# A change to a kernel

A Trainium2 kernel in Tile for eight cores. Each change is traced through the code before it is run; then its result is given, and at the end why.

## The inputs

From the reference program:

~~~python
kernel_name = 'mk_xattn_ffn_d1_seqx_r2_6991c6'
~~~

The reference program's inputs, by name, type and shape, before any split over the cores:

~~~text
x: bfloat16 [4, 1024, 512]
ctx_1024: bfloat16 [4, 1024, 512]
L0_xattn_Wq: bfloat16 [512, 512]
L0_xattn_bq: bfloat16 [512]
L0_xattn_Wk: bfloat16 [512, 512]
L0_xattn_bk: bfloat16 [512]
L0_xattn_Wv: bfloat16 [512, 512]
L0_xattn_bv: bfloat16 [512]
L0_xattn_Wo: bfloat16 [512, 512]
L0_xattn_bo: bfloat16 [512]
L0_ffn_clip_x: bfloat16 [1]
L0_ffn_clip_down: bfloat16 [1]
L0_ffn_w_gate: bfloat16 [1408, 512]
L0_ffn_w_up: bfloat16 [1408, 512]
L0_ffn_w_down: bfloat16 [512, 1408]
~~~

## The kernel

This version passes the check below.

~~~python
import ml_dtypes
import numpy as np
import concourse.bass as bass
import concourse.tile as tile
from concourse import mybir
from concourse.libnrt import (
    PhysicalAddress,
    get_dma_mask_from_physical,
    logical_to_physical_core_id,
)
F32 = mybir.dt.float32
BF16 = mybir.dt.bfloat16
I8 = mybir.dt.int8
ALU = mybir.AluOpType
ACTF = mybir.ActivationFunctionType
AX = mybir.AxisListType
I32 = mybir.dt.int32
BIG = 1.0e25
ENG = mybir.EngineType
D = 512
H = 16
DH = 32
SCALE = DH ** -0.5
NI = 11
NPBF = ml_dtypes.bfloat16
def input_shard_spec():
    b = ("core_a", "core_b")
    e = ("core_a", "core_b", "hbm")
    return {
        "x": (b, None, None),
        "ctx_1024": (b, None, None),
        "L0_ffn_w_down": (e, None),
    }
def kernel(tc, ins, outs):
    nc = tc.nc
    out = outs[0]
    x, ctx = ins["x"], ins["ctx_1024"]
    group = [list(range(8))]
    def core_target(arm, rank):
        base = arm.logical - arm.logical % 8
        phys = logical_to_physical_core_id(base + rank, arm.node_id_4, trn_type="TRN2")
        pa = PhysicalAddress.from_phys(phys, node_id=arm.node_id_4)
        mask = get_dma_mask_from_physical(int(arm) % 128, phys)
        return pa, mask
    pid = nc.partition_id()
    par = pid % 2
    from contextlib import ExitStack
    with ExitStack() as es:
        sb = es.enter_context(tc.sbuf_pool(name="sb", bufs=1))
        dr = None
        def T(shape, dt, name, **kw):
            return sb.tile(shape, dt, name=name, **kw)
        kT_own = T([128, 4, 512], BF16, "kT_own")
        kT_par = T([128, 4, 512], BF16, "kT_par")
        v_own = T([128, 4, H, DH + 1], BF16, "v_own")
        v_par = T([128, 4, H, DH + 1], BF16, "v_par")
        wgu_all = T([128, 8, 3, 4, 128], BF16, "wgu_all")
        wd_all = T([128, 8, NI, 64], BF16, "wd_all")
        mx1_all = T([1, 8, 1], F32, "mx1_all")
        mx2_all = T([1, 8, 1], F32, "mx2_all")
        outg = [T([128, 8, 512], BF16, f"outg{t}") for t in range(4)]
        chunks = [(0, 0, 256), (0, 256, 512), (1, 0, 256), (1, 256, 512), (2, 0, 256), (2, 256, 512), (3, 0, 256), (3, 256, 512)]
        cc = es.enter_context(
            tc.collective(
                replica_groups=group,
                shared_outs=[kT_par[:], v_par[:], wgu_all[:], wd_all[:], mx1_all[:], mx2_all[:]]
                + [o[:] for o in outg],
                sems=7 + len(chunks),
            )
        )
        s_k0, s_k1, s_v, s_wgu, s_wd, s_m1, s_m2, *s_out = cc.sems
        c_in = T([128, 4, D], BF16, "c_in")
        x_in = T([128, 4, D], BF16, "x_in")
        cv = ctx[0].rearrange("(s p h) d -> h p s d", h=2, p=128)
        xv = x[0].rearrange("(s p h) d -> h p s d", h=2, p=128)
        wts = {}
        def load_w(n, eng):
            w = T([128, 4, D], BF16, n, tag=n)
            eng.dma_start(out=w[:], in_=ins["L0_xattn_" + n][:, :].rearrange("(k p) n -> p k n", p=128))
            wts[n] = w
        id_d = nc.inline_tensor(np.eye(128, dtype=np.float32).astype(NPBF), name="id_tab")
        warm = T([128, 512], BF16, "warm")
        nc.vector.memset(warm[:], 0.0)
        with tc.manual_schedule(engines={ENG.SP, ENG.Activation}):
            idf_d = nc.inline_tensor(np.eye(128, dtype=np.float32), name="idf_tab")
            ident = T([128, 128], BF16, "ident")
            for arm in tc.SwitchCoreId([ENG.SP, ENG.Activation], n=512):
                hh = arm.logical % 2
                for src, dst in ((xv, x_in), (cv, c_in)):
                    for q0, eng in ((0, nc.sync), (2, nc.scalar)):
                        eng.dma_start(out=dst[:, q0 : q0 + 2], in_=src[hh, :, q0 : q0 + 2])
                    if src is xv:
                        nc.sync.dma_start(out=ident[:], in_=id_d[:, :])
            load_w("Wk", nc.scalar)
            bqT = T([128, 4], BF16, "bqT")
            bkT = T([128, 4], BF16, "bkT")
            nc.sync.dma_start(out=bkT[:], in_=ins["L0_xattn_bk"][:].rearrange("(g p) -> p g", p=128))
            nc.sync.dma_start(out=bqT[:], in_=ins["L0_xattn_bq"][:].rearrange("(g p) -> p g", p=128))
            load_w("Wq", nc.sync)
            load_w("Wv", nc.sync)
            bv_b = T([128, D], BF16, "bv_b")
            bo_b = T([128, D], BF16, "bo_b")
            nc.sync.dma_start(out=bv_b[:], in_=ins["L0_xattn_bv"][:].unsqueeze(0).broadcast_to([128, D]))
            wg_in = T([128, 3, D], BF16, "wg_in")
            wd_in = T([64, 128 * NI], BF16, "wd_in")
            for arm in tc.SwitchCoreId([ENG.SP], n=512):
                rk = arm.logical % 8
                r6 = rk % 6
                for m, n, r0 in ((0, "L0_ffn_w_gate", 128 * rk), (1, "L0_ffn_w_up", 128 * rk),
                                 (2, "L0_ffn_w_gate" if r6 < 3 else "L0_ffn_w_up", 1024 + 128 * (r6 % 3))):
                    nc.sync.dma_start(out=wg_in[:, m], in_=ins[n][r0 : r0 + 128, :])
            nc.sync.dma_start(out=wd_in[:], in_=ins["L0_ffn_w_down"][:, :])
            load_w("Wo", nc.sync)
            nc.sync.dma_start(out=bo_b[:], in_=ins["L0_xattn_bo"][:].unsqueeze(0).broadcast_to([128, D]))
            clipv = T([128, 2], BF16, "clipv")
            nc.sync.dma_start(out=clipv[:, 0:1], in_=ins["L0_ffn_clip_x"][:].unsqueeze(0).broadcast_to([128, 1]))
            nc.sync.dma_start(out=clipv[:, 1:2], in_=ins["L0_ffn_clip_down"][:].unsqueeze(0).broadcast_to([128, 1]))
            mk = np.zeros((2, 128, 2, 128), np.float32)
            for hh in range(2):
                for ti, kh in enumerate((hh, 1 - hh)):
                    kk = kh + 2 * np.arange(128)[:, None]
                    qq = hh + 2 * np.arange(128)[None, :]
                    mk[hh, :, ti, :] = (qq >= kk)
            mk_d = nc.inline_tensor(mk.reshape(2, 128, 256).astype(NPBF), name="mk_tab")
            mask = T([128, 2, 128], BF16, "mask")
            nc.sync.dma_start(
                out=mask[:].rearrange("p t q -> p (t q)"),
                in_=mk_d[:, :, :][bass.ds(par, 1)].rearrange("o p q -> (o p) q"),
            )
            identf = T([128, 128], F32, "identf")
            nc.sync.dma_start(out=identf[:], in_=idf_d[:, :])
        ones1 = T([1, 128], F32, "ones1")
        nc.vector.memset(ones1[:], 1.0)
        ones1b = T([1, 128], BF16, "ones1b")
        nc.vector.memset(ones1b[:], 1.0)
        onesp = T([128, 1], F32, "onesp")
        nc.vector.memset(onesp[:], 1.0)
        mhalf = T([128, 4], F32, "mhalf")
        nc.vector.memset(mhalf[:], -0.5)
        psA = ExitStack()
        psS = psA.enter_context(tc.psum_pool(name="psS", bufs=2))
        psN = psA.enter_context(tc.psum_pool(name="psN", bufs=2))
        psP = psA.enter_context(tc.psum_pool(name="psP", bufs=2))
        qp = es.enter_context(tc.sbuf_pool(name="qp", bufs=2))
        frA = ExitStack()
        pb = frA.enter_context(tc.sbuf_pool(name="pb", bufs=8))
        def pp(shape, dt):
            return psP.tile(shape, dt, name="pp", tag="pp")
        nacc = [0]
        def pa(shape, dt):
            nacc[0] += 1
            return pp(shape, dt) if nacc[0] % 2 else psN.tile(shape, dt, name="acc", tag="acc")
        def transp(src_blocks, dst, evac, alloc=None):
            pt = (alloc or pp)([128, 4, 128], BF16)
            for k, s in enumerate(src_blocks):
                nc.tensor.transpose(pt[:, k, :], s, ident[:])
            evac(dst, pt[:])
        def ev_dve(dst, src):
            nc.vector.tensor_copy(out=dst, in_=src)
        def ev_act(dst, src):
            nc.scalar.copy(out=dst, in_=src)
        def partner_send(dst, src, sem):
            for arm in tc.SwitchCoreId([ENG.Pool], n=512):
                r = arm.logical % 8
                pa, msk = core_target(arm, r ^ 1)
                cc.remote_dma(dst, src, remote_sem=sem, pid=pa.pnc, routing_id=pa.rid, dma_engine_mask=msk)
        def ln_rs(mv, rs, t0, nt, pfx):
            ve = T([128, 4], F32, pfx + f"_ve{t0}")
            nc.vector.tensor_scalar(out=ve[:, t0 : t0 + nt], in0=mv[:, t0 : t0 + nt, 1], scalar1=1e-5, scalar2=None, op0=ALU.add)
            nc.gpsimd.tensor_tensor(out=rs[:, t0 : t0 + nt], in0=ve[:, t0 : t0 + nt], in1=mhalf[:, t0 : t0 + nt], op=ALU.pow)
        cT = T([128, 4, 512], BF16, "cT")
        mv1 = T([128, 4, 2], F32, "mv1")
        rs1 = T([128, 4], F32, "rs1")
        st1 = T([128, 4, 6], F32, "st1")
        xn = T([128, 4, D], BF16, "xn")
        xnT = T([128, 4, 512], BF16, "xnT")
        qbd = T([128, 4, H, 128], BF16, "qbd")
        xres = T([128, 4, D], F32, "xres")
        bkf = T([128, 4], F32, "bkf")
        bqf = T([128, 4], F32, "bqf")
        sig = T([128, 2], F32, "sig")
        kTs = (kT_own, kT_par)
        vs = (v_own, v_par)
        rd_all = T([128, 4, H], F32, "rd_all")
        x1 = xres
        st2 = T([128, 4, 6], F32, "st2")
        mv2 = T([128, 4, 2], F32, "mv2")
        rs2 = T([128, 4], F32, "rs2")
        xn2 = T([128, 4, D], BF16, "xn2", tag="Wv")
        xnT2 = T([128, 4, 512], BF16, "xnT2", tag="Wk")
        pm1 = T([128, 5], F32, "pm1")
        def k_proj(m):
            pk = pp([128, 512], F32) if m >= 2 else psS.tile([128, 512], F32, name="sc", tag="sc")
            for k in range(4):
                nc.tensor.matmul(pk[:], lhsT=wts["Wk"][:, k, 128 * m : 128 * m + 128], rhs=cT[:, k, :],
                                 start=(k == 0), stop=(k == 3))
            nc.scalar.activation(out=kT_own[:, m, :], in_=pk[:], func=ACTF.Identity, bias=bkf[:, m : m + 1])
        def k_send(m, sem):
            partner_send(kT_par[:, m : m + 2], kT_own[:, m : m + 2], sem)
            cc.wait_inc(sem, 16, acquire=[kT_par[:, m : m + 2]])
        def q_proj(m):
            pq = pp([128, 512], F32)
            for k in range(4):
                nc.tensor.matmul(pq[:], lhsT=wts["Wq"][:, k, 128 * m : 128 * m + 128], rhs=xnT[:, k, :],
                                 start=(k == 0), stop=(k == 3))
            qT = qp.tile([128, 4, 128], BF16, name="qT", tag="qT")
            nc.scalar.activation(out=qT[:], in_=pq[:].rearrange("p (t q) -> p t q", q=128), func=ACTF.Identity,
                                 bias=bqf[:, m : m + 1])
            for j in range(4):
                r = slice(32 * j, 32 * j + 32)
                nc.vector.tensor_copy(out=qbd[r, :, 4 * m + j, :], in_=qT[r])
        def v_proj(t):
            pv_ = pp([128, 512], F32)
            for k in range(4):
                nc.tensor.matmul(pv_[:], lhsT=cT[:, k, 128 * t : 128 * t + 128], rhs=wts["Wv"][:, k, :],
                                 start=(k == 0), stop=(k == 3))
            nc.vector.tensor_tensor(out=v_own[:, t, :, 0:DH], in0=pv_[:].rearrange("p (h d) -> p h d", d=DH),
                                    in1=bv_b[:].rearrange("p (h d) -> p h d", d=DH), op=ALU.add)
        def v_send():
            partner_send(v_par[:], v_own[:], s_v)
            cc.wait_inc(s_v, 16, acquire=[v_par[:]])
        units = []
        for hf in range(2):
            units += [(s, g, s) for s in range(3) for g in (2 * hf, 2 * hf + 1)]
        units += [(3, g, s) for g in range(4) for s in (3, 0, 1, 2)]
        NU = len(units)
        Ps, accs, a_t = {}, {}, {}
        def scores(i):
            qt, g, seg = units[i]
            sc = psS.tile([128, 2, 4, 128], F32, name="sc", tag="sc")
            for ti in range(2):
                nc.tensor.matmul(sc[:, ti], lhsT=kTs[ti][:, g, 128 * seg : 128 * seg + 128], rhs=qbd[:, qt, 4 * g : 4 * g + 4, :],
                                 start=True, stop=True)
            P = pb.tile([128, 2, 4, 128], BF16, name="P", tag="P")
            nc.scalar.activation(out=P[:], in_=sc[:], func=ACTF.Exp, scale=SCALE)
            if qt == 3 and seg == 3:
                nc.gpsimd.tensor_tensor(out=P[:], in0=P[:], in1=mask[:].unsqueeze(2).broadcast_to([128, 2, 4, 128]), op=ALU.mult)
            Ps[i] = P
        def pv(i):
            P = Ps.pop(i)
            qt, g, seg = units[i]
            first_seg = seg == (3 if qt == 3 else qt)
            last_seg = seg == (2 if qt == 3 else qt)
            hf = g // 2
            if g % 2 == 0 and first_seg:
                accs[0] = psN.tile([128, 8, DH + 1], F32, name="acc", tag="acc")
            acc = accs[0]
            for j in range(4):
                for ti in range(2):
                    nc.tensor.matmul(acc[:, 4 * (g % 2) + j, :], lhsT=P[:, ti, j, :], rhs=vs[ti][:, seg, 4 * g + j, :],
                                     start=(g % 2 == 0 and first_seg and j == 0 and ti == 0), stop=(last_seg and ti == 1),
                                     skip_group_check=True)
            if last_seg and g % 2 == 1:
                if hf == 0:
                    a_t[qt] = pb.tile([128, 512], BF16, name="a_t", tag="a_t", bufs=4)
                rd = rd_all[:, qt, 8 * hf : 8 * hf + 8]
                nc.vector.reciprocal(out=rd, in_=acc[:, :, DH])
                nc.vector.tensor_tensor(out=a_t[qt][:, 256 * hf : 256 * hf + 256].rearrange("p (h d) -> p h d", d=DH),
                                        in0=acc[:, :, 0:DH], in1=rd.unsqueeze(2).broadcast_to([128, 8, DH]), op=ALU.mult)
        aTs, po_ = {}, {}
        def o_a(t, k0=0, k1=4, on_act=False):
            if k0 == 0:
                aTs[t] = pb.tile([128, 4, 128], BF16, name="aT", tag="aT", bufs=4)
            pt = pp([128, 4, 128], BF16)
            for k in range(k0, k1):
                nc.tensor.transpose(pt[:, k, :], a_t[t][:, 128 * k : 128 * k + 128], ident[:])
            (ev_act if on_act else ev_dve)(aTs[t][:, k0:k1], pt[:, k0:k1])
        def o_mm(t, g0, g1, first):
            for g in range(g0, g1):
                nc.tensor.matmul(po_[t][:], lhsT=aTs[t][:, g, :], rhs=wts["Wo"][:, g, :], start=(first and g == 0), stop=(g == 3))
        def o_stats(t, src):
            nc.vector.bn_stats(out=st2[:, t, :], in_=src)
            nc.vector.bn_aggr(out=mv2[:, t, :], in_=st2[:, t, :])
            ln_rs(mv2, rs2, t, 1, "ln2")
        def o_b(t):
            po_[t] = pp([128, 512], F32)
            o_mm(t, 0, 4, True)
            nc.vector.tensor_tensor(out=x1[:, t, :], in0=po_[t][:], in1=xres[:, t, :], op=ALU.add)
            o_stats(t, x1[:, t, :])
        def o_c(t):
            nc.vector.tensor_scalar(out=xn2[:, t, :], in0=x1[:, t, :], scalar1=mv2[:, t, 0:1], scalar2=rs2[:, t : t + 1],
                                    op0=ALU.subtract, op1=ALU.mult)
        def o_m(t):
            nc.vector.tensor_reduce(out=pm1[:, t : t + 1], in_=xn2[:, t, :], axis=AX.X, op=ALU.max, apply_absolute_value=True)
        def o_d(t):
            transp([xn2[:, t, 128 * k : 128 * k + 128] for k in range(4)], xnT2[:, :, 128 * t : 128 * t + 128], ev_dve)
        mxw = T([128, 3], F32, "mxw")
        scw = T([128, 3], F32, "scw")
        inw = T([128, 3], F32, "inw")
        w8 = T([128, 3, D], I8, "w8")
        wq = T([128, 3, D], BF16, "wq")
        own_gu = T([128, 3, 4, 128], BF16, "wgu_own")
        mxd = T([64, 1], F32, "mxd")
        scd = T([64, 1], F32, "scd")
        ind = T([64, 1], F32, "ind")
        wd8 = T([64, 128 * NI], I8, "wd8")
        wdq = T([64, 128 * NI], BF16, "wdq")
        own_d = T([128, NI, 64], BF16, "wd_own")
        def gu_max(m):
            nc.vector.tensor_reduce(out=mxw[:, m : m + 1], in_=wg_in[:, m], axis=AX.X, op=ALU.max, apply_absolute_value=True)
        def gu_scale():
            nc.vector.tensor_scalar(out=scw[:], in0=mxw[:], scalar1=1.0 / 127.0, scalar2=None, op0=ALU.mult)
            nc.vector.reciprocal(out=inw[:], in_=scw[:])
        def gu_quant(m):
            nc.vector.tensor_scalar(out=w8[:, m], in0=wg_in[:, m], scalar1=inw[:, m : m + 1], scalar2=None, op0=ALU.mult)
            nc.vector.tensor_scalar(out=wq[:, m], in0=w8[:, m], scalar1=scw[:, m : m + 1], scalar2=None, op0=ALU.mult)
        def gu_tr(m):
            transp([wq[:, m, 128 * k : 128 * k + 128] for k in range(4)], own_gu[:, m], ev_dve)
        def gu_send():
            inc = cc.remote_dma_broadcast_einops(
                wgu_all[:].rearrange("p r m k c -> p r (m k c)"), own_gu[:].rearrange("p m k c -> p (m k c)"),
                remote_sem=s_wgu, repeat="R p c -> S p R c")
            cc.wait_inc(s_wgu, inc, acquire=[wgu_all[:]])
        def d_max():
            nc.vector.tensor_reduce(out=mxd[:], in_=wd_in[:], axis=AX.X, op=ALU.max, apply_absolute_value=True)
            nc.vector.tensor_scalar(out=scd[:], in0=mxd[:], scalar1=1.0 / 127.0, scalar2=None, op0=ALU.mult)
            nc.vector.reciprocal(out=ind[:], in_=scd[:])
        def d_q8():
            nc.vector.tensor_scalar(out=wd8[:], in0=wd_in[:], scalar1=ind[:], scalar2=None, op0=ALU.mult)
        def d_q():
            nc.vector.tensor_scalar(out=wdq[:], in0=wd8[:], scalar1=scd[:], scalar2=None, op0=ALU.mult)
        def d_tr():
            for t0, n in ((0, 8), (8, 3)):
                pt = pp([128, 8, 64], BF16)
                for i in range(n):
                    t = t0 + i
                    nc.tensor.transpose(pt[:, i, :], wdq[:, 128 * t : 128 * t + 128], ident[0:64, 0:64])
                nc.vector.tensor_copy(out=own_d[:, t0 : t0 + n, :], in_=pt[:, 0:n, :])
        def d_send():
            inc = cc.remote_dma_broadcast_einops(
                wd_all[:].rearrange("p r t c -> p r (t c)"), own_d[:].rearrange("p t c -> p (t c)"),
                remote_sem=s_wd, repeat="R p c -> S p R c")
            cc.wait_inc(s_wd, inc, acquire=[wd_all[:]])
        sg1 = T([1, 2, 128], F32, "sg1")
        def clip_scales():
            nc.scalar.activation(out=sig[:], in_=clipv[:], func=ACTF.Exp, scale=-1.0)
            nc.vector.tensor_scalar(out=sig[:], in0=sig[:], scalar1=1.0, scalar2=None, op0=ALU.add)
            nc.vector.reciprocal(out=sig[:], in_=sig[:])
            nc.vector.tensor_scalar(out=sig[:], in0=sig[:], scalar1=1.0 / 127.0, scalar2=None, op0=ALU.mult)
            for m in range(2):
                nc.gpsimd.tensor_copy(out=sg1[:, m], in_=sig[0:1, m : m + 1].broadcast_to([1, 128]))
        def warm_pe(n):
            pw = pp([128, 512], F32)
            for _ in range(n):
                nc.tensor.matmul(pw[:], lhsT=warm[:, 0:128], rhs=warm[:], start=True, stop=True)
        gmin = T([128, 1], F32, "gmin")
        gsum = T([128, 1], F32, "gsum")
        gok = T([128, 1], F32, "gok")
        unsafe = T([1, 1], I32, "unsafe")
        def guard_flags():
            flat = rd_all[:].rearrange("p t h -> p (t h)")
            nc.vector.tensor_reduce(out=gmin[:], in_=flat, axis=AX.X, op=ALU.min)
            nc.vector.tensor_reduce(out=gsum[:], in_=flat, axis=AX.X, op=ALU.add)
            nc.vector.tensor_scalar(out=gok[:], in0=gmin[:], scalar1=1.0 / BIG, scalar2=None, op0=ALU.is_gt)
            nc.vector.scalar_tensor_tensor(out=gok[:], in0=gsum[:], scalar=BIG, in1=gok[:], op0=ALU.is_lt, op1=ALU.mult)
        def guard_count():
            pc = pp([1, 1], F32)
            nc.tensor.matmul(pc[:], lhsT=onesp[:], rhs=gok[:], start=True, stop=True)
            nc.vector.tensor_scalar(out=unsafe[:], in0=pc[:], scalar1=127.5, scalar2=None, op0=ALU.is_lt)
        def redo_attention():
            mT = pb.tile([128, 2, 128], F32, name="mT", tag="mT", bufs=1)
            pt = pp([128, 2, 128], BF16)
            for ti in range(2):
                nc.tensor.transpose(pt[:, ti, :], mask[:, ti, :], ident[:])
            nc.vector.tensor_scalar(out=mT[:], in0=pt[:], scalar1=1.0, scalar2=1.0e30, op0=ALU.subtract, op1=ALU.mult)
            a_f = pb.tile([128, 4, 512], BF16, name="a_f", tag="a_f", bufs=1)
            with tc.For_i(0, H, 1) as h:
                for qt in range(4):
                    segs = (0, 1, 2, 3) if qt == 3 else (qt,)
                    n = len(segs)
                    ps = psS.tile([128, 4, 2, 128], F32, name="sc", tag="sc")
                    for si, seg in enumerate(segs):
                        for ti in range(2):
                            nc.tensor.matmul(
                                ps[:, si, ti, :],
                                lhsT=qbd[:, qt, bass.ds(h, 1), :].rearrange("p o q -> p (o q)"),
                                rhs=kTs[ti][:, bass.ds(h // 4, 1), 128 * seg : 128 * seg + 128].rearrange("p o q -> p (o q)"),
                                start=True, stop=True)
                    if qt == 3:
                        nc.vector.tensor_tensor(out=ps[:, 3], in0=ps[:, 3], in1=mT[:], op=ALU.add)
                    sm = pb.tile([128, 4], F32, name="sm", tag="sm", bufs=2)
                    nc.vector.tensor_reduce(out=sm[:, 0:1], in_=ps[:, 0:n], axis=AX.XYZ, op=ALU.max)
                    nc.vector.tensor_scalar(out=sm[:, 1:2], in0=sm[:, 0:1], scalar1=-SCALE, scalar2=None, op0=ALU.mult)
                    Pq = pb.tile([128, 4, 2, 128], BF16, name="P", tag="P")
                    nc.scalar.activation(out=Pq[:, 0:n], in_=ps[:, 0:n], func=ACTF.Exp, bias=sm[:, 1:2], scale=SCALE,
                                         accum_out=sm[:, 2:3])
                    nc.vector.reciprocal(out=sm[:, 3:4], in_=sm[:, 2:3])
                    pT = pp([128, 4, 2, 128], BF16)
                    for si in range(n):
                        for ti in range(2):
                            nc.tensor.transpose(pT[:, si, ti, :], Pq[:, si, ti, :], ident[:])
                    PT = pb.tile([128, 4, 2, 128], BF16, name="P", tag="P")
                    nc.vector.tensor_copy(out=PT[:, 0:n], in_=pT[:, 0:n])
                    acc = psN.tile([128, DH], F32, name="acc", tag="acc")
                    for si, seg in enumerate(segs):
                        for ti in range(2):
                            nc.tensor.matmul(acc[:], lhsT=PT[:, si, ti, :],
                                             rhs=vs[ti][:, seg, bass.ds(h, 1), 0:DH].rearrange("p o d -> p (o d)"),
                                             start=(si == 0 and ti == 0), stop=(si == n - 1 and ti == 1))
                    nc.vector.tensor_scalar(out=a_f[:, qt, bass.ds(h * DH, DH)], in0=acc[:], scalar1=sm[:, 3:4], scalar2=None,
                                            op0=ALU.mult)
            with tc.For_i(0, 4, 1) as qv:
                def at(ap):
                    return ap[:, bass.ds(qv, 1)].rearrange("p o d -> p (o d)")
                aT = pb.tile([128, 4, 128], BF16, name="aT", tag="aT", bufs=4)
                transp([a_f[:, bass.ds(qv, 1), 128 * k : 128 * k + 128].rearrange("p o d -> p (o d)") for k in range(4)],
                       aT[:], ev_act)
                po = pp([128, 512], F32)
                nc.tensor.matmul(po[:], lhsT=ident[:], rhs=at(x_in), start=True, stop=False)
                nc.tensor.matmul(po[:], lhsT=ones1b[:], rhs=bo_b[0:1, :], start=False, stop=False)
                for g in range(4):
                    nc.tensor.matmul(po[:], lhsT=aT[:, g, :], rhs=wts["Wo"][:, g, :], start=False, stop=(g == 3))
                nc.scalar.copy(out=at(x1), in_=po[:])
                st = pb.tile([128, 12], F32, name="st", tag="st", bufs=1)
                nc.vector.bn_stats(out=st[:, 0:6], in_=po[:])
                nc.vector.bn_aggr(out=st[:, 6:8], in_=st[:, 0:6])
                nc.vector.tensor_scalar(out=st[:, 8:9], in0=st[:, 7:8], scalar1=1e-5, scalar2=None, op0=ALU.add)
                nc.gpsimd.tensor_tensor(out=st[:, 9:10], in0=st[:, 8:9], in1=mhalf[:, 0:1], op=ALU.pow)
                nc.vector.tensor_scalar(out=at(xn2), in0=po[:], scalar1=st[:, 6:7], scalar2=st[:, 9:10],
                                        op0=ALU.subtract, op1=ALU.mult)
                nc.vector.tensor_reduce(out=pm1[:, bass.ds(qv, 1)], in_=at(xn2), axis=AX.X, op=ALU.max,
                                        apply_absolute_value=True)
                transp([xn2[:, bass.ds(qv, 1), 128 * k : 128 * k + 128].rearrange("p o d -> p (o d)") for k in range(4)],
                       xnT2[:, :, bass.ds(qv * 128, 128)], ev_act)
        with tc.manual_schedule(engines={ENG.PE, ENG.Activation, ENG.DVE, ENG.Pool}):
            warm_pe(14)
            nc.gpsimd.memset(qbd[:, :, 0:4, :], 0.0)
            nc.gpsimd.memset(qbd[:, :, 4:8, :], 0.0)
            nc.gpsimd.memset(v_own[:, :, :, DH : DH + 1], 1.0)
            for t0 in (0, 2):
                for t in range(t0, t0 + 2):
                    nc.vector.bn_stats(out=st1[:, t, :], in_=x_in[:, t, :])
                for t in range(t0, t0 + 2):
                    nc.vector.bn_aggr(out=mv1[:, t, :], in_=st1[:, t, :])
                ln_rs(mv1, rs1, t0, 2, "ln1")
            nc.gpsimd.tensor_copy(out=bkf[:], in_=bkT[:])
            nc.gpsimd.tensor_copy(out=bqf[:], in_=bqT[:])
            def x_norm(t):
                nc.vector.tensor_scalar(out=xn[:, t, :], in0=x_in[:, t, :], scalar1=mv1[:, t, 0:1], scalar2=rs1[:, t : t + 1],
                                        op0=ALU.subtract, op1=ALU.mult)
            def x_tr(t, ev):
                transp([xn[:, t, 128 * k : 128 * k + 128] for k in range(4)], xnT[:, :, 128 * t : 128 * t + 128], ev, pa)
            x_norm(0)
            x_norm(1)
            for t in range(4):
                transp([c_in[:, t, 128 * k : 128 * k + 128] for k in range(4)], cT[:, :, 128 * t : 128 * t + 128],
                       ev_dve if t % 2 else ev_act, pa)
            x_norm(2)
            x_norm(3)
            x_tr(0, ev_act)
            x_tr(1, ev_dve)
            k_proj(0)
            x_tr(2, ev_act)
            x_tr(3, ev_dve)
            k_proj(1)
            k_send(0, s_k0)
            nc.gpsimd.memset(qbd[:, :, 8:12, :], 0.0)
            nc.gpsimd.memset(qbd[:, :, 12:16, :], 0.0)
            q_proj(0)
            q_proj(1)
            def x_res(t):
                nc.gpsimd.tensor_tensor(out=xres[:, t, :], in0=x_in[:, t, :], in1=bo_b[:], op=ALU.add)
            v_proj(0)
            def o_res():
                po = po_[3] = pp([128, 512], F32)
                nc.tensor.matmul(po[:], lhsT=ident[:], rhs=x_in[:, 3, :], start=True, stop=False)
                nc.tensor.matmul(po[:], lhsT=ones1b[:], rhs=bo_b[0:1, :], start=False, stop=False)
                o_mm(3, 0, 2, False)
            after = {
                0: [lambda: v_proj(1), lambda: v_proj(2)],
                1: [lambda: v_proj(3), v_send, lambda: gu_max(0)],
                2: [lambda: k_proj(2), lambda: gu_max(1)],
                3: [lambda: k_proj(3), lambda: k_send(2, s_k1), lambda: gu_max(2), gu_scale, lambda: gu_quant(0),
                    lambda: gu_quant(1)],
                4: [lambda: q_proj(2), lambda: gu_quant(2)],
                5: [lambda: q_proj(3), lambda: x_res(0), lambda: x_res(1), lambda: x_res(2)],
                6: [lambda: gu_tr(0)],
                7: [lambda: gu_tr(1)],
                8: [lambda: gu_tr(2), gu_send, d_max],
                10: [clip_scales, d_q8],
                11: [d_q],
                12: [lambda: o_a(0, on_act=True)],
                13: [d_tr, d_send],
                14: [lambda: o_b(0), lambda: o_a(1, on_act=True)],
                15: [lambda: o_c(0)],
                16: [lambda: o_b(1), lambda: o_a(2, on_act=True), lambda: o_m(0)],
                17: [lambda: o_c(1)],
                18: [lambda: o_b(2), lambda: o_m(1)],
                19: [lambda: o_d(0), lambda: o_c(2)],
                20: [lambda: o_d(1), lambda: o_m(2)],
                22: [lambda: o_d(2)],
                24: [lambda: o_a(3, 0, 2)],
                26: [o_res],
            }
            npv = 0
            for i in range(NU):
                scores(i)
                lag = 99 if i < 6 else 3
                while npv < i - lag + 1:
                    pv(npv)
                    npv += 1
                for f in after.get(i, []):
                    f()
            while npv < NU:
                pv(npv)
                npv += 1
            po = po_[3]
            o_a(3, 2, 4)
            guard_flags()
            warm_pe(2)
            o_mm(3, 2, 4, False)
            loc3 = T([128, 1], F32, "loc3")
            o_stats(3, po[:])
            dx = T([128, 512], F32, "dx", tag="cT")
            dmax = T([128, 1], F32, "dmax")
            loc = T([128, 1], F32, "m1_loc")
            nc.vector.tensor_scalar(out=dx[:], in0=po[:], scalar1=mv2[:, 3, 0:1], scalar2=None, op0=ALU.subtract)
            nc.vector.tensor_reduce(out=dmax[:], in_=dx[:], axis=AX.X, op=ALU.max, apply_absolute_value=True)
            nc.scalar.copy(out=x1[:, 3, :], in_=po[:])
            nc.vector.tensor_reduce(out=loc3[:], in_=pm1[:, 0:3], axis=AX.X, op=ALU.max)
            nc.vector.tensor_scalar(out=loc[:], in0=dmax[:], scalar1=rs2[:, 3:4], scalar2=loc3[:], op0=ALU.mult, op1=ALU.max)
            snd1 = T([1, 1], F32, "snd1")
            def part_max(loc, snd, mk_ps):
                pt = mk_ps([1, 128], F32)
                nc.tensor.transpose(pt[:], loc[:], identf[:])
                nc.vector.tensor_reduce(out=snd[:], in_=pt[:], axis=AX.X, op=ALU.max)
            warm_pe(8)
            part_max(loc, snd1, pp)
            guard_count()
            nc.vector.tensor_scalar(out=xn2[:, 3, :], in0=dx[:], scalar1=rs2[:, 3:4], scalar2=None, op0=ALU.mult)
            transp([xn2[:, 3, 128 * k : 128 * k + 128] for k in range(4)], xnT2[:, :, 384:512], ev_act)
            bad = nc.values_load(unsafe[0:1, 0:1], min_val=0, max_val=1)
            with tc.If(bad > 0):
                redo_attention()
                nc.vector.tensor_reduce(out=loc[:], in_=pm1[:, 0:4], axis=AX.X, op=ALU.max)
                part_max(loc, snd1, pp)
            def exchange(snd, allbuf, sem, pfx, mk_ps, sg1, fill):
                inc = cc.remote_dma_broadcast_einops(allbuf[:], snd[:], remote_sem=sem, repeat="R p c -> S p R c")
                cc.wait_inc(sem, inc, acquire=[allbuf[:]])
                fill()
                pb_ = mk_ps([128, 8], F32)
                nc.tensor.matmul(pb_[:], lhsT=sg1, rhs=allbuf[:].rearrange("p r c -> p (r c)"), start=True, stop=True)
                gm = T([128, 1], F32, pfx + "_gm")
                nc.vector.tensor_reduce(out=gm[:], in_=pb_[:], axis=AX.X, op=ALU.max)
                return gm
            scr = T([128, 1], F32, "scr")
            nc.scalar.activation(out=scr[:], in_=mhalf[:, 0:1], func=ACTF.Silu)
            s1 = exchange(snd1, mx1_all, s_m1, "m1", pp, sg1[:, 0], lambda: warm_pe(8))
            warm_pe(3)
            i1 = T([128, 1], F32, "i1")
            nc.vector.reciprocal(out=i1[:], in_=s1[:])
            xq8 = T([128, 4, 512], I8, "xq8")
            xqT = T([128, 4, 512], BF16, "xqT", tag="Wq")
            for k in (1, 3):
                nc.scalar.activation(out=xq8[:, k], in_=xnT2[:, k], func=ACTF.Copy, scale=i1[:])
            for k in (0, 1, 2, 3):
                if k % 2 == 0:
                    nc.vector.tensor_scalar(out=xq8[:, k], in0=xnT2[:, k], scalar1=i1[:], scalar2=None, op0=ALU.mult)
                nc.vector.tensor_copy(out=xqT[:, k], in_=xq8[:, k])
        psA.close()
        frA.close()
        psB = es.enter_context(tc.psum_pool(name="psB", bufs=1))
        gp = es.enter_context(tc.sbuf_pool(name="gp", bufs=3))
        hT = gp.tile([128, NI, 512], BF16, name="hT", bufs=1)
        pm2 = T([128, NI + 1], F32, "pm2")
        nb = 0
        def bank(shape, name):
            nonlocal nb
            nb += 1
            return psB.tile(shape, F32, name=f"{name}{nb}", tag=f"b{(nb - 1) % 7}")
        def mxbank(shape, dt):
            return psB.tile(shape, dt, name="mx", tag="mx")
        def wtile(m, k, t):
            if t < 8:
                return wgu_all[:, t, m, k, :]
            return wgu_all[:, t - 8 + 3 * m, 2, k, :]
        def ffn_act(t, pg, pu, c0, c1):
            sg = gp.tile([128, 512], F32, name="sg", tag="sg")
            nc.scalar.activation(out=sg[:, c0:c1], in_=pg[:, c0:c1], func=ACTF.Silu, scale=s1[:])
            nc.vector.tensor_tensor(out=hT[:, t, c0:c1], in0=pu[:, c0:c1], in1=sg[:, c0:c1], op=ALU.mult)
            c = t + (1 if c0 else 0)
            nc.vector.tensor_reduce(out=pm2[:, c : c + 1], in_=hT[:, t, c0:c1], axis=AX.X, op=ALU.max, apply_absolute_value=True)
        with tc.manual_schedule(engines={ENG.PE, ENG.Activation, ENG.DVE}):
            for ts in ((0, 1),) + tuple((t,) for t in range(2, NI)):
                banks = {(t, m): bank([128, 512], "pgu") for t in ts for m in range(2)}
                if len(ts) > 1:
                    order = [(k, t, m) for k in range(4) for t in ts for m in range(2)]
                else:
                    order = [(k, t, m) for t in ts for m in range(2) for k in range(4)]
                for c0, c1 in ((0, 256), (256, 512)) if ts[0] == NI - 1 else ((0, 512),):
                    if c0:
                        banks = {(t, m): bank([128, 512], "pgu") for t in ts for m in range(2)}
                    for k, t, m in order:
                        nc.tensor.matmul(banks[t, m][:, c0:c1], lhsT=wtile(m, k, t), rhs=xqT[:, k, c0:c1], start=(k == 0),
                                         stop=(k == 3))
                    for t in ts:
                        ffn_act(t, banks[t, 0], banks[t, 1], c0, c1)
            def warm_b(n):
                pw = mxbank([128, 512], F32)
                for _ in range(n):
                    nc.tensor.matmul(pw[:], lhsT=warm[:, 0:128], rhs=warm[:], start=True, stop=True)
            loc2 = T([128, 1], F32, "loc2")
            snd2 = T([1, 1], F32, "snd2")
            warm_b(4)
            nc.vector.tensor_reduce(out=loc2[:], in_=pm2[:], axis=AX.X, op=ALU.max)
            part_max(loc2, snd2, mxbank)
            u2 = exchange(snd2, mx2_all, s_m2, "m2", mxbank, sg1[:, 1], lambda: warm_b(8))
            warm_b(3)
            s2 = T([128, 1], F32, "s2")
            i2 = T([128, 1], F32, "i2")
            nc.vector.reciprocal(out=i2[:], in_=u2[:])
            nc.vector.tensor_tensor(out=s2[:], in0=u2[:], in1=s1[:], op=ALU.mult)
        h8s, ots = {}, [o[:, 0] for o in outg]
        def quant(q, a, b, on_act):
            qs = slice(128 * q, 128 * q + 128)
            if on_act:
                nc.scalar.activation(out=h8s[q][:, a:b], in_=hT[:, a:b, qs], func=ACTF.Copy, scale=i2[:])
            else:
                nc.vector.tensor_scalar(out=h8s[q][:, a:b], in0=hT[:, a:b, qs], scalar1=i2[:], scalar2=None, op0=ALU.mult)
        def widen(q, a, b):
            qs = slice(128 * q, 128 * q + 128)
            nc.vector.tensor_copy(out=hT[:, a:b, qs], in_=h8s[q][:, a:b])
        with tc.manual_schedule(engines={ENG.PE, ENG.Activation, ENG.DVE}):
            for q in range(4):
                h8s[q] = gp.tile([128, NI, 128], I8, name="h8", tag="h8", bufs=4)
            quant(0, 4, 8, True)
            quant(0, 8, NI, True)
            for q in range(1, 4):
                quant(q, 0, NI, True)
            quant(0, 0, 4, False)
            for a, b in ((0, 4), (4, 8), (8, 10), (10, NI), ):
                widen(0, a, b)
            for ci, (q, n0, n1) in enumerate(chunks):
                pd = bank([128, 512], "pd")
                for t in range(NI):
                    nc.tensor.matmul(pd[:, 0 : n1 - n0], lhsT=hT[:, t, 128 * q : 128 * q + 128], rhs=wd_all[:, n0 // 64 : n1 // 64, t, :],
                                     start=(t == 0), stop=(t == NI - 1))
                if q < 3 and n0 == 0:
                    widen(q + 1, 0, 8)
                    widen(q + 1, 8, 10)
                    widen(q + 1, 10, NI)
                nc.vector.scalar_tensor_tensor(out=ots[q][:, n0:n1], in0=pd[:, 0 : n1 - n0], scalar=s2[:], in1=x1[:, q, n0:n1],
                                               op0=ALU.mult, op1=ALU.add)
        ov = out[:, :, :].rearrange("b (s p h) d -> s p b h d", h=2, p=128)
        for arm in tc.SwitchCoreId([ENG.Pool, ENG.SP], n=512):
            r = arm.logical % 8
            if r:
                pa, msk = core_target(arm, 0)
            for ci, (q, n0, n1) in enumerate(chunks):
                if r == 0:
                    b0 = 0
                    if ci < 2:
                        nc.sync.dma_start(out=ov[q][:, 0, 0, n0:n1], in_=ots[q][:, n0:n1])
                        b0 = 1
                    cc.wait_inc(s_out[ci], 80, acquire=[outg[q][:, 1:8, n0:n1]])
                    if n1 - n0 == 512:
                        nc.sync.dma_start(out=ov[q][:, b0:4].rearrange("p b h d -> p b (h d)"),
                                          in_=outg[q][:, 2 * b0 : 8].rearrange("p (b h) d -> p b (h d)", h=2))
                    else:
                        for h2, bs in ((1, 0), (0, b0)):
                            nc.sync.dma_start(out=ov[q][:, bs:4, h2, n0:n1],
                                              in_=outg[q][:, :, n0:n1].rearrange("p (b h) d -> p b h d", h=2)[:, bs:4, h2])
                else:
                    cc.remote_dma(outg[q][:, r, n0:n1], ots[q][:, n0:n1], remote_sem=s_out[ci], pid=pa.pnc, routing_id=pa.rid,
                                  dma_engine_mask=msk)
~~~

## The check

Each version is built for the chip and then run in the instruction-level simulator with its race detector on. The run must end, and the outputs must be finite and agree with the reference within bounds. A version can fail by a data race, a semaphore race, a deadlock, NaN or inf, wrong values, a read of memory that it has not written, or a refusal by the build. The simulator fills memory that was never written with NaN and refuses most reads of bytes that still belong to an earlier tile. Tile gives a tile its slot at its first write; tiles of one tag take their slots in the order in which the code first writes them, while other ready work may be reordered; a deadlock over slots is found when the kernel is built.

## Change 1, to the kernel above

~~~diff
--- before.py
+++ after.py
@@ -236,27 +236,35 @@
             if qt == 3 and seg == 3:
                 nc.gpsimd.tensor_tensor(out=P[:], in0=P[:], in1=mask[:].unsqueeze(2).broadcast_to([128, 2, 4, 128]), op=ALU.mult)
             Ps[i] = P
-        def pv(i):
+        pv_order = list(range(12))
+        for b in range(12, NU, 4):
+            pv_order += [b + 1, b, b + 2, b + 3]
+        def norm(qt, h0, h1):
+            rd = rd_all[:, qt, h0:h1]
+            o = accs[0][:, h0 % 8 : h0 % 8 + h1 - h0]
+            nc.vector.reciprocal(out=rd, in_=o[:, :, DH])
+            nc.vector.tensor_tensor(out=a_t[qt][:, 32 * h0 : 32 * h1].rearrange("p (h d) -> p h d", d=DH),
+                                    in0=o[:, :, 0:DH], in1=rd.unsqueeze(2).broadcast_to([128, h1 - h0, DH]), op=ALU.mult)
+        def pv(n):
+            i = pv_order[n]
             P = Ps.pop(i)
             qt, g, seg = units[i]
-            first_seg = seg == (3 if qt == 3 else qt)
-            last_seg = seg == (2 if qt == 3 else qt)
-            hf = g // 2
-            if g % 2 == 0 and first_seg:
+            first = qt < 3 or n % 4 == 0
+            last = qt < 3 or n % 4 == 3
+            if g % 2 == 0 and first:
                 accs[0] = psN.tile([128, 8, DH + 1], F32, name="acc", tag="acc")
             acc = accs[0]
             for j in range(4):
                 for ti in range(2):
                     nc.tensor.matmul(acc[:, 4 * (g % 2) + j, :], lhsT=P[:, ti, j, :], rhs=vs[ti][:, seg, 4 * g + j, :],
-                                     start=(g % 2 == 0 and first_seg and j == 0 and ti == 0), stop=(last_seg and ti == 1),
+                                     start=(g % 2 == 0 and first and j == 0 and ti == 0), stop=(last and ti == 1),
                                      skip_group_check=True)
-            if last_seg and g % 2 == 1:
-                if hf == 0:
-                    a_t[qt] = pb.tile([128, 512], BF16, name="a_t", tag="a_t", bufs=4)
-                rd = rd_all[:, qt, 8 * hf : 8 * hf + 8]
-                nc.vector.reciprocal(out=rd, in_=acc[:, :, DH])
-                nc.vector.tensor_tensor(out=a_t[qt][:, 256 * hf : 256 * hf + 256].rearrange("p (h d) -> p h d", d=DH),
-                                        in0=acc[:, :, 0:DH], in1=rd.unsqueeze(2).broadcast_to([128, 8, DH]), op=ALU.mult)
+            if last and g == 1:
+                a_t[qt] = pb.tile([128, 512], BF16, name="a_t", tag="a_t", bufs=4)
+            if last and qt == 3 and g >= 2:
+                norm(3, 4 * g, 4 * g + 4)
+            elif last and g % 2 == 1:
+                norm(qt, 4 * g - 4, 4 * g + 4)
         aTs, po_ = {}, {}
         def o_a(t, k0=0, k1=4, on_act=False):
             if k0 == 0:
@@ -356,6 +364,10 @@
         def guard_count():
             pc = pp([1, 1], F32)
             nc.tensor.matmul(pc[:], lhsT=onesp[:], rhs=gok[:], start=True, stop=True)
+            pcs.append(pc)
+        pcs = []
+        def guard_test():
+            pc = pcs[0]
             nc.vector.tensor_scalar(out=unsafe[:], in0=pc[:], scalar1=127.5, scalar2=None, op0=ALU.is_lt)
         def redo_attention():
             mT = pb.tile([128, 2, 128], F32, name="mT", tag="mT", bufs=1)
@@ -465,7 +477,7 @@
                 po = po_[3] = pp([128, 512], F32)
                 nc.tensor.matmul(po[:], lhsT=ident[:], rhs=x_in[:, 3, :], start=True, stop=False)
                 nc.tensor.matmul(po[:], lhsT=ones1b[:], rhs=bo_b[0:1, :], start=False, stop=False)
-                o_mm(3, 0, 2, False)
+                o_mm(3, 0, 3, False)
             after = {
                 0: [lambda: v_proj(1), lambda: v_proj(2)],
                 1: [lambda: v_proj(3), v_send, lambda: gu_max(0)],
@@ -490,7 +502,7 @@
                 20: [lambda: o_d(1), lambda: o_m(2)],
                 22: [lambda: o_d(2)],
                 24: [lambda: o_a(3, 0, 2)],
-                26: [o_res],
+                27: [o_res],
             }
             npv = 0
             for i in range(NU):
@@ -499,41 +511,45 @@
                 while npv < i - lag + 1:
                     pv(npv)
                     npv += 1
+                    if npv == NU - 3:
+                        after[i] = after.get(i, []) + [lambda: o_a(3, 2, 3)]
                 for f in after.get(i, []):
                     f()
             while npv < NU:
                 pv(npv)
                 npv += 1
             po = po_[3]
-            o_a(3, 2, 4)
+            loc3 = T([128, 1], F32, "loc3")
+            o_a(3, 3, 4)
             guard_flags()
-            warm_pe(2)
-            o_mm(3, 2, 4, False)
-            loc3 = T([128, 1], F32, "loc3")
+            nc.vector.tensor_reduce(out=loc3[:], in_=pm1[:, 0:3], axis=AX.X, op=ALU.max)
+            o_mm(3, 3, 4, False)
+            guard_count()
             o_stats(3, po[:])
+            guard_test()
             dx = T([128, 512], F32, "dx", tag="cT")
             dmax = T([128, 1], F32, "dmax")
             loc = T([128, 1], F32, "m1_loc")
             nc.vector.tensor_scalar(out=dx[:], in0=po[:], scalar1=mv2[:, 3, 0:1], scalar2=None, op0=ALU.subtract)
             nc.vector.tensor_reduce(out=dmax[:], in_=dx[:], axis=AX.X, op=ALU.max, apply_absolute_value=True)
             nc.scalar.copy(out=x1[:, 3, :], in_=po[:])
-            nc.vector.tensor_reduce(out=loc3[:], in_=pm1[:, 0:3], axis=AX.X, op=ALU.max)
             nc.vector.tensor_scalar(out=loc[:], in0=dmax[:], scalar1=rs2[:, 3:4], scalar2=loc3[:], op0=ALU.mult, op1=ALU.max)
             snd1 = T([1, 1], F32, "snd1")
             def part_max(loc, snd, mk_ps):
                 pt = mk_ps([1, 128], F32)
                 nc.tensor.transpose(pt[:], loc[:], identf[:])
                 nc.vector.tensor_reduce(out=snd[:], in_=pt[:], axis=AX.X, op=ALU.max)
-            warm_pe(8)
+            warm_pe(7)
             part_max(loc, snd1, pp)
-            guard_count()
             nc.vector.tensor_scalar(out=xn2[:, 3, :], in0=dx[:], scalar1=rs2[:, 3:4], scalar2=None, op0=ALU.mult)
-            transp([xn2[:, 3, 128 * k : 128 * k + 128] for k in range(4)], xnT2[:, :, 384:512], ev_act)
+            o_d(3)
             bad = nc.values_load(unsafe[0:1, 0:1], min_val=0, max_val=1)
             with tc.If(bad > 0):
                 redo_attention()
                 nc.vector.tensor_reduce(out=loc[:], in_=pm1[:, 0:4], axis=AX.X, op=ALU.max)
-                part_max(loc, snd1, pp)
+                redo = T([1, 1], F32, "redo")
+                part_max(loc, redo, pp)
+                nc.gpsimd.tensor_copy(out=snd1[:], in_=redo[:])
             def exchange(snd, allbuf, sem, pfx, mk_ps, sg1, fill):
                 inc = cc.remote_dma_broadcast_einops(allbuf[:], snd[:], remote_sem=sem, repeat="R p c -> S p R c")
                 cc.wait_inc(sem, inc, acquire=[allbuf[:]])
~~~

### Trace

1. The hunks, in order.
   - a) `pv_order` swaps the first two segments of every qt 3 group. `norm` replaces the inline normalisation, and for qt 3, g >= 2 it runs per 4 heads. Touched: the `acc` bank (psN), `rd_all`, `a_t`, `P` slots.
   - b) `guard_count` is split: the matmul result goes into `pcs`, and `guard_test` reads it (psP tag `pp`).
   - c) `o_res` now ends with `o_mm(3, 0, 3, False)`, so it reads `aTs[3][:, 0..2]`.
   - d) `o_res` moves from key 26 to key 27.
   - e) The loop appends `lambda: o_a(3, 2, 3)` to `after[i]` once `npv == NU - 3`.
   - f) The tail: `loc3` moves earlier, `o_a(3, 3, 4)`, `o_mm(3, 3, 4, False)`, the guard moves, warm counts change, and `o_d(3)` replaces the ScalarE evacuation.
   - g) The If writes `redo`, then a Pool copy into `snd1`.

2. The pv order. The first part of `units` has 2*3*2 = 12 entries and the second 16, so NU = 28. For b = 12 the order is 13, 12, 14, 15; for b = 24 it is 25, 24, 26, 27. At step i the loop runs pv up to n = i - 3. For n = 12 that is i = 15, and `Ps[13]` was set at step 13. For n = 24 it is i = 27, and unit 25 was scored at step 25. No pop misses its key.

3. Do the 8 slots of tag `P` still turn over? Unit u is consumed at n <= u + 1, so at step u + 4 at the latest, while `scores(u + 8)` needs its slot. The first six units wait until step 6, where pv 0 to 3 run. There is room throughout.

4. Accumulation flags with the new order. `first` is n % 4 == 0 for qt 3, which is n = 12, 16, 20, 24. A new `acc` comes at g = 0 (n = 12) and g = 2 (n = 20), and `start` is set on j = 0, ti = 0 only. The Trainium skill's PSUM page says first_mm clears the bits of the whole bank in the written quadrants, and later groups on disjoint columns then overwrite. The heads of g = 1 and g = 3 therefore overwrite on first touch and add after. For qt < 3 both flags are true, as each unit is a whole group.

5. Is `norm(3, 8, 12)` a bank conflict with the g = 3 matmuls? It reads `acc[:, 0:4]` on VectorE after n = 23 while n = 24 writes `acc[:, 4:8]` in the same bank. Tile serialises any same-bank pair of two engines within one tensor, so the pair is ordered. The heads of g = 2 have had their last matmul at n = 23, so the values are complete. Indices: h0 = 8 gives 0:4 and a_t columns 256:384; h0 = 12 gives 4:8 and 384:512; `norm(qt, 4 * g - 4, 4 * g + 4)` with g = 3 gives heads 8 to 16 and 0:8. The width `h1 - h0` matches each time.

6. Is `a_t[3]` ready for its transposes? It is created at g = 1, n = 19 (step 22). `o_a(3, 0, 2)` at step 24 reads columns 0:256, written by `norm(3, 0, 8)`. Columns 256:384 are written after n = 23, at step 26. `o_a(3, 2, 3)` may run from step 26 on.

7. At which step is that lambda appended, and at which place in the list? At i = 26 the loop runs while npv < 24, so it leaves npv = 24. At i = 27 it runs while npv < 25: pv(24), npv becomes 25 = NU - 3. The append is thus at i = 27, where the dictionary already holds `27: [o_res],`. The line `after[i] = after.get(i, []) + [lambda: o_a(3, 2, 3)]` gives `[o_res, o_a(3, 2, 3)]`. `for f in after.get(i, []): f()` then calls `o_res` first.

8. What does `o_res` read at that point? It issues the identity matmul, the bias matmul, then `o_mm(3, 0, 3, False)`: `lhsT=aTs[t][:, g, :]` for g = 0, 1, 2. So far `aTs[3]` has one writer, `o_a(3, 0, 2)`, whose evacuation covers `aTs[t][:, 0:2]`. Block `aTs[3][:, 2, :]` has its only write in the `o_a(3, 2, 3)` traced after `o_res`.

9. Could scheduling put it right? PE and DVE are inside `tc.manual_schedule`, so PE keeps the code's order, and Tile derives dependencies from traced order: the later write gets a write-after-read edge on the matmul, not the reverse. The matmul therefore reads block 2 before any write on every schedule. No race arises, as the edge exists. The bytes are those of tag `aT`, `bufs=4`: tiles 0 to 3 are first written in order. On a fresh slot block 2 was never written; on a slot taken back from an earlier `aT` it would hold that tile's data. Either way it is a read of bytes this tile has not written. Were that read let through, the NaN fill on a fresh slot would make `po` NaN and carry into `x1[:, 3]`.

10. The tail, briefly. psP has two slots: `po` keeps one, and the `pt` of `o_a(3, 3, 4)` and then `pc` take the other. `guard_test` frees `pc` before `warm_pe(7)` needs a slot, and it comes after `o_stats` on VectorE, which waits on nothing behind it. `o_mm(3, 3, 4, False)` stops at g = 3. `loc3` needs `pm1[:, 0:3]`, written by `o_m(0..2)` at steps 16 to 20.

11. The guard and the redo. `rd_all` is full when `guard_flags` runs, since the last `norm` is at n = 27. `unsafe` is written by `guard_test` before `values_load`. In the If, `redo` is written by `part_max` and copied by Pool between two SBUF tiles of shape [1, 1], which GpSimd may do. `o_d(3)` writes `xnT2[:, :, 384:512]` from `xn2[:, 3, :]`, written the line before.

12. Weighing. The accumulation order, slots, bank sharing and guard split close. The fault is the call order at step 27: the g = 2 output matmul consumes `aTs[3][:, 2, :]` ahead of its only write, certain on every schedule and every core. The expected report is an unwritten read; NaN in `po` is the other face of the same fault and ranks second.

Verdict before the run: it reads memory that it has not written, or goes out of bounds (chance of passing: 4 in 100).

### Result

The version read memory that it had not written, or went out of bounds.

~~~text
concourse.bass_interp.WorkerFailure: Worker process crashed during simulation: 1 (exit code 1), 2 (exit code 1), 3 (exit code 1), 4 (exit code 1), 5 (exit code 1), 6 (exit code 1), 7 (exit code 1), 8 (exit code 1)
Worker 1 raised RuntimeError: Attempt to read data for sbuf tensor aT_6504 (id: 115) accessed memory that's uninitialized
(The other workers' errors are in this exception's `raised`, and on stderr.)
~~~

## Trying a fix

Step 8 found this fault: the uninitialized read of sbuf tensor aT_6504 (id: 115), raised by worker 1, fits `aTs[3][:, 2, :]`, read by `o_mm(3, 0, 3, False)` in `o_res`. The appended `o_a(3, 2, 3)` must precede `o_res` at step 27.

~~~diff
--- before.py
+++ after.py
@@ -513,5 +513,5 @@
                     npv += 1
                     if npv == NU - 3:
-                        after[i] = after.get(i, []) + [lambda: o_a(3, 2, 3)]
+                        after[i] = [lambda: o_a(3, 2, 3)] + after.get(i, [])
                 for f in after.get(i, []):
                     f()
~~~

At i = 27 block 2 is transposed and evacuated first, so the g = 2 matmul gets a true read-after-write edge. Its source columns 256:384 were written after n = 23, a step earlier. The `pt` takes one psP slot, then `po` takes a slot, with no third tile held. The remaining risk is a fault in the tail or the If that the early stop hid; slots and guard order there recount cleanly. Chance of passing: 89 in 100.

The patched version passed the check.

The run confirms that calling `o_a(3, 2, 3)` ahead of `o_res` ends the unwritten read, and that no later fault stops this version; it was not run on a chip. The patch cures the fault and keeps the whole change. The same order could be written in the table as `27: [lambda: o_a(3, 2, 3), o_res],` with the append left out. A move of `o_res` to key 28 would not do, since `i` stops at 27 and that entry would never be called.

## Why change 1 failed

The rule that decides the case comes from the check: a plain matmul may not read bytes not yet written. In the first kernel `o_mm(3, 0, 2, False)` protected this place, since it stayed within the two blocks that `o_a(3, 0, 2)` had written.

By the code a chip would be harmed too (not run): the matmul would multiply whatever bytes block 2 held by a block of `Wo` and add the product into `po`.

The trace in hindsight. The forecast before the first run was right, by the real cause. Steps 7 and 8, which decide the case, hold. Recounted: pv n runs at step n + 3 from n = 3 to n = 24, so n = 24 falls at step 27; the last three run after the loop.

Step 9's claim that PE "keeps the code's order" under `tc.manual_schedule` rests on a builder rule not printed, but the write-after-read edge gives the order anyway. Its doubt between a fresh and a reused slot closes as fresh: tag `aT` has `bufs=4`, tile 3 is its fourth tile, and the message says "uninitialized". Steps 3 to 6, 10 and 11 concern code that the repair leaves alone, and the patched version passed.

To carry over. When a change widens a consumer by one block and appends that block's producer to a table of callbacks at run time, work out the trip of the append and its place in that trip's list: the producer must be called before the consumer.
